# Extra short matmuls on the zero operand at the second x group of the convolution

A Trainium2 kernel in raw Bass, reviewed for correctness before it was run.

## The reference

~~~python
import numpy as np
import jax
import jax.numpy as jnp
def _softmax(x, axis=-1):
    return jax.nn.softmax(x, axis=axis)
def _gelu(x):
    return jax.nn.gelu(x, approximate=True)
def _silu(x):
    return jax.nn.silu(x)
def _sigmoid(x):
    return jax.nn.sigmoid(x)
def _layernorm(x, axis=-1, eps=1e-05):
    m = jnp.mean(x, axis=axis, keepdims=True)
    v = jnp.var(x, axis=axis, keepdims=True)
    return (x - m) / jnp.sqrt(v + eps)
def _scatter_add(tgt, idx, src, axis=0):
    return tgt.at[idx].add(src)
def _segment_sum(src, seg, n):
    return jax.ops.segment_sum(src, seg, n)
kernel_name = 'mk_seq_postln_d1_jaxref_r4_bffffa'
def setup_inputs(seed: int=0):
    np.random.seed(seed)
    _w = jnp.asarray
    def _L0_attn_setup():
        import jax, jax.numpy as jnp
        import numpy as np
        from jax import lax
        BLOCK_LEN = 128
        NEG_INF = -1000000000.0
        key = jax.random.key(seed)
        ks = jax.random.split(key, 8)
        N, L, Dm = (2, 2048, 1024)
        W, H, dh = (256, 16, 64)
        s = lambda fan: 1.0 / np.sqrt(fan)
        return {'inputs': jax.random.normal(ks[0], (N, L, Dm), jnp.float32), 'conv_w': jax.random.normal(ks[1], (3, Dm, 3 * W), jnp.float32) * s(3 * Dm), 'conv_b': jnp.zeros((3 * W,), jnp.float32), 'wq': jax.random.normal(ks[2], (W, H, dh), jnp.float32) * s(W), 'bq': jnp.zeros((H, dh), jnp.float32), 'wk': jax.random.normal(ks[3], (W, H, dh), jnp.float32) * s(W), 'bk': jnp.zeros((H, dh), jnp.float32), 'wv': jax.random.normal(ks[4], (W, H, dh), jnp.float32) * s(W), 'bv': jnp.zeros((H, dh), jnp.float32), 'wo': jax.random.normal(ks[5], (H, dh, W), jnp.float32) * s(H * dh), 'bo': jnp.zeros((W,), jnp.float32), 'proj_w': jax.random.normal(ks[6], (W, Dm), jnp.float32) * s(W), 'proj_b': jnp.zeros((Dm,), jnp.float32)}
    _L0_attn_in = _L0_attn_setup()
    def _L0_ffn_setup():
        import jax, jax.numpy as jnp
        import numpy as np
        MAX_THRESHOLD = 1.0 / 8.0
        SCALING = 32.0 / 16.0
        key = jax.random.key(seed)
        ks = jax.random.split(key, 8)
        B_, S, D, O, E, R = (4, 512, 1024, 1024, 8, 16)
        sd = 1.0 / np.sqrt(D)
        return {'x': jax.random.normal(ks[0], (B_, S, D), jnp.float32), 'W_base': jax.random.normal(ks[1], (O, D), jnp.float32) * sd, 'b_base': jax.random.normal(ks[2], (O,), jnp.float32) * 0.01, 'W_gate': jax.random.normal(ks[3], (E, D), jnp.float32) * sd, 'W_thr': jax.random.normal(ks[4], (1, D), jnp.float32) * sd, 'b_thr': jax.random.normal(ks[5], (1,), jnp.float32) * 0.01, 'A': jax.random.normal(ks[6], (E, R, D), jnp.float32) * sd, 'B': jax.random.normal(ks[7], (O,), jnp.float32)[None, :, None] * jnp.zeros((E, O, R), jnp.float32) + jax.random.normal(jax.random.fold_in(key, 7), (E, O, R), jnp.float32) * (1.0 / np.sqrt(R))}
    _L0_ffn_in = _L0_ffn_setup()
    _d = {'L0_attn_inputs': _L0_attn_in['inputs'], 'L0_attn_conv_w': _L0_attn_in['conv_w'], 'L0_attn_conv_b': _L0_attn_in['conv_b'], 'L0_attn_wq': _L0_attn_in['wq'], 'L0_attn_bq': _L0_attn_in['bq'], 'L0_attn_wk': _L0_attn_in['wk'], 'L0_attn_bk': _L0_attn_in['bk'], 'L0_attn_wv': _L0_attn_in['wv'], 'L0_attn_bv': _L0_attn_in['bv'], 'L0_attn_wo': _L0_attn_in['wo'], 'L0_attn_bo': _L0_attn_in['bo'], 'L0_attn_proj_w': _L0_attn_in['proj_w'], 'L0_attn_proj_b': _L0_attn_in['proj_b'], 'L0_ffn_W_base': _L0_ffn_in['W_base'], 'L0_ffn_b_base': _L0_ffn_in['b_base'], 'L0_ffn_W_gate': _L0_ffn_in['W_gate'], 'L0_ffn_W_thr': _L0_ffn_in['W_thr'], 'L0_ffn_b_thr': _L0_ffn_in['b_thr'], 'L0_ffn_A': _L0_ffn_in['A'], 'L0_ffn_B': _L0_ffn_in['B']}
    _x0 = _d['L0_attn_inputs']
    _d['L0_attn_inputs'] = jax.random.normal(jax.random.fold_in(jax.random.key(seed), 1), (2, 2048, 1024), dtype=_x0.dtype)
    del _x0
    return _d
def reference(L0_attn_inputs, L0_attn_conv_w, L0_attn_conv_b, L0_attn_wq, L0_attn_bq, L0_attn_wk, L0_attn_bk, L0_attn_wv, L0_attn_bv, L0_attn_wo, L0_attn_bo, L0_attn_proj_w, L0_attn_proj_b, L0_ffn_W_base, L0_ffn_b_base, L0_ffn_W_gate, L0_ffn_W_thr, L0_ffn_b_thr, L0_ffn_A, L0_ffn_B):
    def _L0_attn_ref(inputs, conv_w, conv_b, wq, bq, wk, bk, wv, bv, wo, bo, proj_w, proj_b):
        import jax, jax.numpy as jnp
        import numpy as np
        from jax import lax
        BLOCK_LEN = 128
        NEG_INF = -1000000000.0
        N, L, Dm = inputs.shape
        x = lax.conv_general_dilated(inputs, conv_w, window_strides=(1,), padding='SAME', dimension_numbers=('NWC', 'WIO', 'NWC')) + conv_b
        q, k, v = jnp.split(x, 3, axis=-1)
        W_ = q.shape[-1]
        nb = L // BLOCK_LEN
        q = q.reshape(N * nb, BLOCK_LEN, W_)
        k = k.reshape(N * nb, BLOCK_LEN, W_)
        v = v.reshape(N * nb, BLOCK_LEN, W_)
        dh = wq.shape[-1]
        qh = jnp.einsum('btd,dhe->bthe', q, wq) + bq
        kh = jnp.einsum('btd,dhe->bthe', k, wk) + bk
        vh = jnp.einsum('btd,dhe->bthe', v, wv) + bv
        scale = 1.0 / jnp.sqrt(jnp.asarray(dh, qh.dtype))
        scores = jnp.einsum('bqhe,bkhe->bhqk', qh * scale, kh)
        causal = jnp.tril(jnp.ones((BLOCK_LEN, BLOCK_LEN), bool))
        scores = jnp.where(causal, scores, NEG_INF)
        p = jax.nn.softmax(scores, axis=-1)
        o = jnp.einsum('bhqk,bkhe->bqhe', p, vh)
        o = jnp.einsum('bqhe,hed->bqd', o, wo) + bo
        o = o.reshape(N, L, W_)
        return o @ proj_w + proj_b
    def _L0_ffn_ref(x, W_base, b_base, W_gate, W_thr, b_thr, A, B):
        import jax, jax.numpy as jnp
        import numpy as np
        MAX_THRESHOLD = 1.0 / 8.0
        SCALING = 32.0 / 16.0
        base = jnp.einsum('bsd,od->bso', x, W_base) + b_base
        D = x.shape[-1]
        xf = x.reshape(-1, D)
        gate_logits = jax.nn.softmax(xf @ W_gate.T, axis=-1)
        thresholds = jax.nn.sigmoid(xf @ W_thr.T + b_thr) * MAX_THRESHOLD
        adapted = gate_logits - thresholds
        selected = (adapted >= 0).astype(x.dtype)
        weights = adapted * selected
        wsum = jnp.sum(weights, axis=-1, keepdims=True)
        wsum = jnp.where(wsum == 0, jnp.ones_like(wsum), wsum)
        weights = weights / wsum
        h = jnp.einsum('nd,erd->ner', xf, A)
        moe = jnp.einsum('ner,ne,eor->no', h, weights, B) * SCALING
        out = base + moe.reshape(base.shape)
        return out
    x = L0_attn_inputs
    x = _layernorm(x + _L0_attn_ref(x, L0_attn_conv_w, L0_attn_conv_b, L0_attn_wq, L0_attn_bq, L0_attn_wk, L0_attn_bk, L0_attn_wv, L0_attn_bv, L0_attn_wo, L0_attn_bo, L0_attn_proj_w, L0_attn_proj_b), axis=-1)
    x = _layernorm(x + _L0_ffn_ref(x, L0_ffn_W_base, L0_ffn_b_base, L0_ffn_W_gate, L0_ffn_W_thr, L0_ffn_b_thr, L0_ffn_A, L0_ffn_B), axis=-1)
    return x
_drawn_inputs = setup_inputs
def setup_inputs(seed=0):
    import zlib
    import numpy as np
    out = dict(_drawn_inputs(seed))
    spreads = {'L0_attn_conv_b': (0.0, 0.1),
     'L0_attn_bq': (0.0, 0.1),
     'L0_attn_bk': (0.0, 0.8),
     'L0_attn_bv': (0.0, 0.1),
     'L0_attn_bo': (0.0, 0.1),
     'L0_attn_proj_b': (0.0, 0.1)}
    factors = {'L0_ffn_b_base': 8.0}
    for name, (base, spread) in spreads.items():
        noise = np.random.default_rng([zlib.crc32(name.encode()), seed]).standard_normal(out[name].shape)
        drawn = base * np.exp(spread * noise) if base else spread * noise
        out[name] = jnp.asarray(drawn.astype(out[name].dtype))
    for name, factor in factors.items():
        out[name] = (out[name] * factor).astype(out[name].dtype)
    return out
~~~

## The kernel before

This version passed the check below.

Parts that the change does not touch are left out, as marked.

~~~python
import math
from collections import namedtuple
from contextlib import ExitStack
import numpy as np
import concourse.bass as bass
from concourse import mybir
F32 = mybir.dt.float32
F32R = mybir.dt.float32r
ALU = mybir.AluOpType
ACT = mybir.ActivationFunctionType
AX_X = mybir.AxisListType.X
P = 128
BATCH, SEQ, DM = 2, 2048, 1024
TOK = BATCH * SEQ
STAGES = 4
TAPS = 3
WB = 256
HEADS, DH = 16, 64
HE = HEADS * DH
EXPERTS, RANK = 8, 16
ER = EXPERTS * RANK
ST = 512
NST = TOK // ST
ST_SEQ = SEQ // ST
BLK = ST // P
NBLK = TOK // P
CC = DM // P
CF = 3 * WB // P
KC = WB // P
HP = HEADS // 2
XS = 3
WCOLS = DM + ER + EXPERTS + 2
GATE0 = DM + ER
MAIN = 768
TAILW = WCOLS - MAIN
TAIL_PITCH = 512
TAIL_DM = DM - MAIN
BANKS = ((0, 384), (384, MAIN), (MAIN, WCOLS))
QUAD = 4
UT = 1024
UQ = UT // QUAD
NU = TOK // UT
CPG = 2
GRAN = CC // CPG
FP = CF // 2
CHUNK = 2 * 2 * CF * P
ARENA = CC * CHUNK
MASK_ROWS = P // QUAD
MASK_STORES = QUAD
SCRATCH = 20880
SMALL = 80992
SCORE_SMALL = 81152
Phase = namedtuple("Phase", "sync gpsimd scalar vector tensor")
LAST = BANKS[2][1] - BANKS[2][0]
EPS = 1e-5
SCORE_SCALE = 1.0 / 8.0
MASKED = -1e30
LOWEST = -3.0e38
MAX_THRESHOLD, SCALING = 1.0 / 8.0, 2.0
HI, LO = 0, 1
PASSES = ((HI, HI), (HI, LO), (LO, HI))
class AttentionStart:
    V, K, Q = (4, 6), (2, 4), (0, 2)
    WV, WK, WQ, WO = range(4)
    NW = KC * HE
    def __init__(self, ctx, nc):
        def sb(name, shape, dt):
            return ctx.enter_context(nc.sbuf_tensor(name, shape, dt))
        def sem(name):
            return ctx.enter_context(nc.semaphore(name))
        NW, TILE = self.NW, CF * ST
        self.banks = [ctx.enter_context(nc.psum_tensor(f"bank{chr(97 + i)}", [P, ST], F32)) for i in range(8)]
# ... lines 73 to 85 left out
        self.wv_loaded, self.stage_loaded = sem("wv_loaded"), sem("weight_stage_loaded")
        self.w_hi, self.w_lo = sem("attn_w_hi"), sem("attn_w_lo")
        self.zeroed, self.masks = sem("attn_zeroed"), sem("attn_masks")
        self.c_loaded = sem("conv_tile_loaded")
# ... lines 90 to 99 left out
def conv_phase(ctx, nc, xT, conv_w, conv_b, convT, attn, attn_w, q_bias, k_bias, v_bias, o_bias):
    SW = 3
    U = SW * NU
    J = GRAN * U
    ST_E = FP * NU
    n_of = [0, 1, 2, 3, 1, 2, 3, 0, 0, 1, 2, 3]
    CE_FIRST = (4, 28)
    M_COUNT = FP
    WR = 3
    KTAPS = CF * P
    def sweep_of(j):
        return j // (GRAN * NU)
    def ce_index(j):
        if CE_FIRST[0] <= j < GRAN * NU:
            return j - CE_FIRST[0]
        if CE_FIRST[1] <= j < 2 * GRAN * NU:
            return j - CE_FIRST[1] + GRAN * (NU - 1)
        return None
    def ce_source(j):
        n, g = n_of[j // GRAN], j % GRAN
        return GRAN * (n - 1) + g if n else GRAN * (NU - 1) + g
    def pieces(j):
        return [(u, p) for u in range(NU, U) for p in range(FP) if GRAN * u + 6 + p == j]
    def sem(name):
        return ctx.enter_context(nc.semaphore(name))
    w = attn.arena[:].rearrange("p (c i k n) -> p c i k n", c=CC, i=2, k=2)
    craw = attn.craw[:].rearrange("p f n -> p (f n)")
    T = attn.at("x_planes", [P, 2, 3, CPG, UQ], F32, 0)
    XR = CPG * QUAD * (UQ + 1)
    xraws = attn.at("x_raw", [P, 2, XR], F32, 62464)
    ybuf = attn.at("conv_y", [P, TAPS * KTAPS], F32, 53248)
    wraw = [a.rearrange("p (k n) -> p k n", k=TAPS)
            for a in (craw[:, 0:TAPS * KTAPS], attn.stages[:, 0:TAPS * KTAPS], ybuf[:])]
    lbuf = attn.at("conv_l", [P, 2 * QUAD * UQ], F32, 45056)
    xs = attn.at("x_split", [P, XS, 2, 2, CPG, UQ], F32R, 12288)
    mbuf = attn.at("conv_m", [P, 2, 2 * 2 * UQ], F32, 36864)
    mask4 = attn.at("mask_by_phase", [MASK_ROWS, QUAD, P], F32, 78912)
    bias = attn.at("conv_bias", [P, CF], F32, 80960)
    table = attn.at("table_load", [P, 2], F32, SCORE_SMALL + 256)[:]
    HALF = 2 * 2 * UQ
    xraw = [xraws[:, i, :].rearrange("p (c r n) -> p c r n", c=CPG, r=QUAD) for i in range(2)]
    ce = [lbuf[:, i * HALF:(i + 1) * HALF].rearrange("p (k c n) -> p k c n", k=2, c=CPG) for i in range(2)]
    def pair_view(a):
        return a.rearrange("p (f k n) -> p f k n", f=2, k=2)
    m = [pair_view(mbuf[:, i, :]) for i in range(2)] + [pair_view(attn.out[:].rearrange("p f n -> p (f n)"))]
    L = [lbuf[:].rearrange("p (i f k n) -> p i f k n", i=2, f=2, k=2),
         xraws[:, 1, 0:2 * HALF].rearrange("p (i f k n) -> p i f k n", i=2, f=2, k=2)]
    Y = [ybuf[:, 0:2 * HALF].rearrange("p (f n) -> p f n", f=2),
         xraws[:, 0, 0:2 * HALF].rearrange("p (f n) -> p f n", f=2)]
    ce_dram = nc.dram_tensor("ce_scratch", [GRAN * NU, P, 2, CPG, UQ], F32).ap()
    m_dram = nc.dram_tensor("m_scratch", [NU, FP, P, 2, 2, UQ], F32).ap()
    sd_dram = nc.dram_tensor("sd_scratch", [NU, FP, P, 2, 2, UQ], F32).ap()
    acc = [bank[:].rearrange("p (k n) -> p k n", k=2) for bank in attn.banks[0:CF]]
    bias_loaded = sem("conv_bias_loaded")
    w_loaded = [sem(f"conv_w_loaded{i}") for i in range(WR)]
    w_step, w_mix = sem("conv_w_summed"), sem("conv_w_mixed")
    w_hi, w_lo = sem("conv_w_hi"), sem("conv_w_lo")
    x_loaded = [sem(f"x_loaded{i}") for i in range(2)]
    t_loaded = [sem(f"planes_loaded{i}") for i in range(2)]
    x_step, x_mix, x_hi, x_lo = sem("x_step"), sem("x_mixed"), sem("x_hi"), sem("x_lo")
    x_used = sem("x_used")
    first_loaded, first_mix = sem("first_x_loaded"), sem("first_x_mixed")
    first_hi, first_lo = sem("first_x_hi"), sem("first_x_lo")
    first_w_loaded, first_w_hi, first_w_lo = sem("first_w_loaded"), sem("first_w_hi"), sem("first_w_lo")
    WARM = 52
    zeros, warm_ready = attn.arena[:, ARENA - UQ:ARENA], sem("warm_ready")
    FIRST_COLS = slice(0, CF * P // 2), slice(CF * P // 2, CF * P)
    ce_ready, ce_stored = sem("ce_ready"), [sem(f"ce_stored{i}") for i in range(2)]
    acc_done, m_free = sem("conv_acc_done"), sem("conv_m_free")
    m_stored = [sem(f"conv_m_stored{i}") for i in range(M_COUNT)]
    sd_stored = [sem(f"conv_sd_stored{i}") for i in range(M_COUNT)]
    l_loaded = [sem(f"conv_l_loaded{i}") for i in range(2)]
    fin_step = sem("conv_finish_step")
    evac, fin_done = attn.evac, attn.fin_done
    y_stored = attn.y_stored
    stored = attn.stored
    def sync(sp):
        def load_x(j):
            if j >= 2:
                sp.wait_ge(x_mix, j - 1)
                if ce_index(j - 2) is not None:
                    sp.wait_ge(ce_ready, ce_index(j - 2) + 1)
            sp.dma_start(xraw[j % 2], xT[n_of[j // GRAN], j % GRAN]).then_inc(x_loaded[j % 2], 16)
        def load_w(n):
            if n >= WR:
                sp.wait_ge(w_lo, n - WR + 1)
            if n < CC:
                sp.dma_start(wraw[n % WR][:, 0:TAPS:2, :],
                             conv_w[n % CC][:, 0:TAPS:2, :]).then_inc(w_loaded[n % WR], 16)
            else:
                sp.dma_start(wraw[n % WR], conv_w[n % CC]).then_inc(w_loaded[n % WR], 16)
        def load_first_w(h):
            sp.dma_start(wraw[0][:, 0:TAPS:2, FIRST_COLS[h]],
                         conv_w[0][:, 0:TAPS:2, FIRST_COLS[h]]).then_inc(first_w_loaded if h == 0 else w_loaded[0], 16)
        def store_ce(j):
            q = ce_index(j)
            sp.wait_ge(ce_ready, q + 1)
            sp.dma_start(ce_dram[q], ce[q % 2]).then_inc(ce_stored[q % 2], 16)
        def load_planes(j):
            q = ce_source(j)
            sp.wait_ge(x_lo, j - 1)
            sp.wait_ge(ce_stored[q % 2], 16 * (q // 2 + 1))
            sp.dma_start(T[:, j % 2, 0:3:2], ce_dram[q]).then_inc(t_loaded[j % 2], 16)
        def store_sd(u, p):
            e = FP * (u - NU) + p
            sp.wait_ge(fin_done, e + 1)
            sp.dma_start(sd_dram[n_of[u], p], m[p]).then_inc(sd_stored[p], 16)
        def load_l(u, p):
            e = FP * (u - 2 * NU) + p
            if e == 0:
                for i in range(2):
                    sp.wait_ge(ce_stored[i], 16 * GRAN * NU // 2)
                for i in range(M_COUNT):
                    sp.wait_ge(m_stored[i], 16 * NU)
            elif e == 1:
                sp.wait_ge(x_mix, 2 * GRAN * NU)
            else:
                sp.wait_ge(fin_done, ST_E + e - 1)
            sp.wait_ge(sd_stored[p], 16 * (n_of[NU:2 * NU].index(n_of[u]) + 1))
            for i, src in enumerate((sd_dram, m_dram)):
                sp.dma_start(L[e % 2][:, i], src[n_of[u], p]).then_inc(l_loaded[e % 2], 16)
        def store_y(u, p):
            e = FP * (u - 2 * NU) + p
            sp.wait_ge(fin_done, ST_E + e + 1)
            for h in range(2):
                sp.dma_start(convT[2 * n_of[u] + h][:, 2 * p:2 * p + 2, :],
                             Y[e % 2][:, :, h * ST:(h + 1) * ST]).then_inc(y_stored[e % 2], 16)
        def load_attn_w(n):
            if n > attn.WK:
                sp.wait_ge(attn.w_lo, n)
            sp.dma_start(attn.stage, attn_w[n]).then_inc(attn.stage_loaded, 16)
        def load_first_weights():
            sp.wait_ge(w_lo, SW * CC)
            sp.dma_start(craw[:, 0:attn.NW], attn_w[attn.WV]).then_inc(attn.wv_loaded, 16)
            load_attn_w(attn.WK)
        def load_first_tile():
            sp.wait_ge(attn.w_lo, attn.WV + 1)
            sp.wait_ge(y_stored[0], 64)
            sp.wait_ge(y_stored[1], 32)
# ... lines 239 to 254 left out
        for j in range(1, GRAN):
            load_x(j)
            for n in range(CPG * j, CPG * j + CPG):
                load_w(n)
            if j == GRAN - 1:
                sp.dma_start(bias[:], conv_b).then_inc(bias_loaded, 16)
        for j in range(GRAN, 2 * GRAN * NU):
# ... lines 262 to 270 left out
            if 18 <= j < 18 + GRAN:
                for n in range(CPG * (j - 18) + WR, min(CPG * (j - 17) + WR, CC)):
                    load_w(CC + n)
            if 24 <= j < 24 + WR:
# ... lines 275 to 277 left out
        for j in range(2 * GRAN * NU, J):
# ... lines 279 to 282 left out
            if 33 <= j < 33 + GRAN:
                for n in range(CPG * (j - 33) + WR, min(CPG * (j - 32) + WR, CC)):
                    load_w(2 * CC + n)
            if j == 41:
# ... lines 287 to 309 left out
    def gpsimd(pool):
        nc.gpsimd.memset(zeros.bitcast(F32), 0.0).then_inc(warm_ready, 1)
        nc.gpsimd.memset(table, 0.0).then_inc(attn.zeroed, 1)
        nc.gpsimd.memset(mask4[:], 0.0).then_inc(attn.zeroed, 1)
# ... lines 314 to 322 left out
    def scalar(act):
# ... lines 324 to 334 left out
        def split_weights(n):
# ... lines 336 to 338 left out
            else:
                act.wait_ge(w_mix, n - CC + 1)
                wait_used(GRAN * NU * s - GRAN + c // CPG)
            nc.scalar.activation(w[:, c, HI], wraw[n % WR][:, 0:TAPS:2, :], ACT.Copy).then_inc(w_hi, 1)
        def evacuate(u, pieces=range(FP)):
# ... lines 344 to 388 left out
        for j in range(1, J):
            if j < GRAN:
                split_weights(CPG * j)
            if j == GRAN + 1:
                evacuate(0, (0, 1))
            split_x(j)
            if j < GRAN:
                split_weights(CPG * j + 1)
            if j == GRAN + 1:
                evacuate(0, (2,))
            elif j > GRAN + 1 and j % GRAN == 1:
                evacuate(j // GRAN - 1)
            for s in range(1, SW):
                g = j - (GRAN * NU * s - 1)
                if 0 <= g < GRAN:
                    for n in range(CPG * g, CPG * g + CPG):
                        split_weights(CC * s + n)
        split_attn(attn.WV, craw[:, 0:attn.NW], attn.wv_loaded, 16, J - 3)
# ... lines 407 to 414 left out
    def vector(dve):
# ... lines 416 to 475 left out
        def split_weights(n):
            c = n % CC
            dve.wait_ge(w_hi, n + 1)
            nc.vector.tensor_tensor(w[:, c, LO], wraw[n % WR][:, 0:TAPS:2, :], w[:, c, HI].bitcast(F32),
                                    ALU.subtract).then_inc(w_lo, 1)
        def finish_first(u, p):
            e = FP * (u - NU) + p
# ... lines 483 to 487 left out
        def finish_second(u, p, halves=(0, 1)):
            e = FP * (u - 2 * NU) + p
            if 0 in halves:
                dve.wait_ge(evac, FP * u + p + 1)
                if e == 0:
                    dve.wait_ge(w_lo, SW * CC)
                elif e == 1:
                    dve.wait_ge(x_mix, 2 * GRAN * NU)
# ... lines 496 to 521 left out
        def split_attn(n, raw):
            dve.wait_ge(attn.w_hi, n + 1)
            nc.vector.tensor_tensor(attn.w[n][:, LO, :], raw, attn.w[n][:, HI, :].bitcast(F32),
                                    ALU.subtract).then_inc(attn.w_lo, 1)
        def change_weights(j):
            for s in range(1, SW):
# ... lines 528 to 530 left out
                if 0 <= g < GRAN:
                    for c in range(CPG * g, CPG * g + CPG):
                        if WR <= c + 1 < CC:
                            mix_weights(CC * s + c + 1)
# ... lines 535 to 549 left out
        def split_first_weights(h):
            dve.wait_ge(first_w_hi if h == 0 else w_hi, 1)
            nc.vector.tensor_tensor(w[:, 0, LO, :, FIRST_COLS[h]], wraw[0][:, 0:TAPS:2, FIRST_COLS[h]],
                                    w[:, 0, HI, :, FIRST_COLS[h]].bitcast(F32),
                                    ALU.subtract).then_inc(first_w_lo if h == 0 else w_lo, 1)
        mix_first(0)
        split_first_x(0)
        split_first_weights(0)
        split_first_weights(1)
        mix_first(1)
        split_weights(1)
        split_first_x(1)
        mix(1)
        for j in range(1, J):
            early = GRAN < j < 2 * GRAN * NU - 1
            if early:
                mix(j + 1)
            for u, p in pieces(j):
                finish(u, p)
            if j < GRAN:
                split_weights(CPG * j)
            split_x(j)
            if j < GRAN:
                split_weights(CPG * j + 1)
            if not early and j < J - 1:
                mix(j + 1)
            change_weights(j)
        split_attn(attn.WV, craw[:, 0:attn.NW])
        finish(U - 2, 2)
        split_attn(attn.WK, attn.stage)
        for n, (a, b) in enumerate((attn.V, attn.K, attn.Q)):
            dve.wait_ge(attn.c_hi, n + 1)
            nc.vector.tensor_tensor(attn.cs[:, LO, a:b, :], attn.craw[:, a:b, :],
                                    attn.cs[:, HI, a:b, :].bitcast(F32), ALU.subtract).then_inc(attn.c_lo, 1)
        finish_second(U - 1, 0, (0,))
        split_attn(attn.WQ, attn.stage)
        attn.finish_conv = finish_second
    def tensor(pe):
        def products(j, c, f):
            u = j // GRAN
            for k in range(2):
                for i, (a, b) in enumerate(PASSES):
                    last = nc.tensor.matmul(acc[f][:, k, :], w[:, c, a, k, f * P:(f + 1) * P],
                                            xs[:, j % XS, b, k, c % CPG, :], start=(c == 0 and k == 0 and i == 0),
                                            stop=(c == CC - 1 and k == 1 and i == 2), skip_group_check=True)
            if c == CC - 1 and f % 2 == 1:
                last.then_inc(acc_done, 1)
            return last
        def wait_bank(u, f):
            if u > 0 and f % 2 == 0:
                pe.wait_ge(evac, FP * (u - 1) + f // 2 + 1)
        pe.wait_ge(warm_ready, 1)
        for _ in range(WARM):
            nc.tensor.matmul(attn.banks[7][:, 0:UQ], zeros[:, 0:P], zeros, start=True, stop=True)
        for u in range(U):
            for g in range(GRAN):
                j = GRAN * u + g
                chunks = range(CPG * g, CPG * g + CPG)
                if j > 0:
                    pe.wait_ge(x_lo, j + 1)
                if u % NU == 0 and g < GRAN - 1:
                    for c in chunks:
                        if j == 0:
                            pe.wait_ge(first_lo if c == 0 else x_lo, 1)
                        pe.wait_ge(first_w_lo if c == 0 and j == 0 else w_lo,
                                   1 if c == 0 and j == 0 else CC * (u // NU) + c + 1)
                        for f in range(CF):
                            if j == 0 and c == 0 and f == CF // 2:
                                pe.wait_ge(w_lo, 1)
                            if c == 0:
                                wait_bank(u, f)
                            last = products(j, c, f)
                else:
                    if u % NU == 0:
                        pe.wait_ge(w_lo, CC * (u // NU + 1))
                    for f in range(CF):
                        if g == 0:
                            wait_bank(u, f)
                        for c in chunks:
                            last = products(j, c, f)
                if g < GRAN - 1:
                    last.then_inc(x_used, 1)
    return Phase(sync, gpsimd, scalar, vector, tensor)
class FfnStart:
    LAST_TAILS = 2
    def __init__(self, ctx, nc, attn, proj_w, ffn_w, lora_b):
        def sem(name):
            return ctx.enter_context(nc.semaphore(name))
        def parts(a, n):
            return attn.arena[:, a:a + 2 * n].rearrange("p (i n) -> p i n", i=2)
        qk = attn.at("q_and_k", [P, 2, 2, ST], F32, 0)
        self.k, self.q = qk[:, 0, :, :], qk[:, 1, :, :]
        second, kept = attn.start[1], CC - self.LAST_TAILS
        spare = second + 2 * MAIN * CC
        near = (attn.start[attn.WO] - spare) // (2 * TAIL_PITCH)
        tails = [attn.arena[:, spare:spare + near * 2 * TAIL_PITCH].rearrange("p (k i n) -> p k i n", k=near, i=2),
                 attn.at("tail_weights", [P, kept - near, 2, TAIL_PITCH], F32R, 45376),
                 attn.at("last_tail_weights", [P, self.LAST_TAILS, 2, TAIL_PITCH], F32R, 320)]
        self.wp = [parts(attn.start[attn.WV] + 2 * DM * k, DM) for k in range(KC)]
        self.wf = [parts(second + 2 * MAIN * k, MAIN) for k in range(CC)]
        order = [(0, k) for k in range(near)] + [(1, k) for k in range(1, kept - near)] + [(1, 0)]
        order += [(2, k) for k in range(self.LAST_TAILS)]
        self.wt = [tails[n][:, k, :, 0:TAILW] for n, k in order]
        self.wb = parts(attn.start[attn.WO] + 2 * attn.NW, DM)
        wo = attn.start[attn.WO]
        self.x1T = attn.arena[:, wo:wo + 4 * DM].rearrange("p (i h k n) -> p i h k n", i=2, h=2, k=CC)
        self.stage = [attn.stages[:, i * WCOLS:(i + 1) * WCOLS] for i in range(2)]
        self.stage += [attn.at(f"weight_stage{i}", [P, WCOLS], F32, a)[:] for i, a in ((2, 61760), (3, 66432))]
        f = [(ffn_w[k], ((self.wt[k], MAIN, WCOLS), (self.wf[k], 0, MAIN)), WCOLS) for k in range(CC)]
        p = [(proj_w[k], ((self.wp[k], 0, DM),), DM) for k in range(KC)]
        self.weights = [(lora_b, ((self.wb, 0, DM),), DM)] + p + f
        self.AFTER_V, self.AFTER_QK = 1, 1 + KC
        self.AFTER_HEADS = self.AFTER_QK + kept - 1
        self.AFTER_SCORES = len(self.weights) - self.LAST_TAILS
        raw = attn.craw[:].rearrange("p f n -> p (f n)")
        self.xt = raw[:, 0:2 * DM].rearrange("p (i n) -> p i n", i=2)
        self.yr = raw[:, 2 * DM:2 * DM + 2 * KC * P].rearrange("p (i k n) -> p i k n", i=2, k=KC)
        self.ys = attn.at("y_split", [P, 2, 2, KC, P], F32R, 71488)
        self.pb = attn.at("proj_b_rows", [P, DM], F32, 75584)
        self.w_loaded = [sem(f"ffn_w_loaded{i}") for i in range(STAGES)]
        self.w_hi = sem("ffn_w_hi")
        self.w_lo = [sem(f"ffn_w_lo{n}") for n in range(len(self.weights))]
        self.pb_loaded = sem("proj_b_loaded")
        self.x_loaded = [sem(f"x_tile_loaded{i}") for i in range(2)]
# ... lines 674 to 690 left out
        self.first_x1 = attn.bv
        self.banks_of_1 = attn.banks[2], attn.banks[3]
    LN_STEPS = 3
    def split_high(self, nc, n, scale=1.0):
# ... lines 695 to 702 left out
    def project_half(self, nc, i, par, h, bank):
        n = 0
        for kc in range(KC):
            for a, b in PASSES:
                mm = nc.tensor.matmul(bank[:], self.ys[:, par, a, kc, :], self.wp[kc][:, b, h * ST:(h + 1) * ST],
                                      start=(n == 0), stop=(n == 5))
                n += 1
# ... lines 710 to 734 left out
def attention_phase(ctx, nc, convT, attn, yT, ffn, x, y_blocks, proj_b):
    PAIRS = NST * HP
    def sem(name):
        return ctx.enter_context(nc.semaphore(name))
# ... lines 739 to 750 left out
    y = attn.out[:, 0:KC, :]
    ps_y = attn.banks[4:6]
    ps_s = (attn.banks[0], attn.banks[1]), (attn.banks[2], attn.banks[3])
    ps_k, ps_q = (attn.banks[0], attn.banks[2]), (attn.banks[1], attn.banks[3])
    ps_t = (attn.banks[0], attn.banks[1]), (attn.banks[3], attn.banks[6])
    ps_o, ps_v = attn.banks[6:8], (attn.banks[2], attn.banks[7])
    FIRST_KQ = {0: (attn.banks[7], attn.banks[0]), 1: attn.banks[2:4], 2: (attn.banks[5], attn.banks[4])}
    FIRST_V = (attn.banks[6], attn.banks[5], attn.banks[4], attn.banks[7])
# ... lines 759 to 762 left out
    def wo(part, s, cols):
        return w[attn.WO][:, part, :].rearrange("p (k n) -> p k n", k=HP)[:, s, cols]
    w_hi, w_lo = attn.w_hi, attn.w_lo
    c_loaded, c_hi, c_lo = attn.c_loaded, attn.c_hi, attn.c_lo
    v_done, v_ready = sem("v_done"), sem("v_ready")
# ... lines 768 to 777 left out
    V, K, Q = attn.V, attn.K, attn.Q
    STEPS = HP // 2
    LAST_STEP = STEPS - 1
# ... lines 781 to 791 left out
    POOL_SHARE, AFTER_SCORES_SEEN, ROOT_AHEAD = (1, 2, 3, 4, 6, 7), 4, 6
# ... lines 793 to 796 left out
    def sync(sp):
# ... lines 798 to 818 left out
        for n, (src, _, cols) in enumerate(ffn.weights):
            if n == ffn.AFTER_V:
                store(NST - 2)
            if n >= STAGES:
                sp.wait_ge(ffn.w_lo[n - STAGES], 1)
            sp.dma_start(ffn.stage[n % STAGES][:, 0:cols], src).then_inc(ffn.w_loaded[n % STAGES], 16)
        store(NST - 1)
    def gpsimd(pool):
# ... lines 827 to 839 left out
        for n in POOL_SHARE:
# ... lines 841 to 844 left out
            pool.wait_ge(ffn.w_hi, n + 1)
            ffn.split_low(nc.gpsimd, n).then_inc(ffn.w_lo[n], 1)
    def scalar(act):
        def split(parts):
# ... lines 849 to 945 left out
        act.wait_ge(attn.bias_loaded, 64)
        kq_out(0, 0, True)
        kq_out(1, 1, True)
        exp(0, 0)
        exp(1, 1)
        kq_out(2, 2, True)
        kq_out(3, 3)
        act.wait_ge(attn.stage_loaded, 48)
# ... lines 954 to 957 left out
    def vector(dve):
# ... lines 959 to 995 left out
        def split_ffn(n):
            dve.wait_ge(ffn.w_hi, n + 1)
            ffn.split_low(nc.vector, n).then_inc(ffn.w_lo[n], 1)
        def split_b():
            raw, hi, lo = ffn.stage[0][:, 0:DM], ffn.wb[:, HI, :].bitcast(F32), ffn.wb[:, LO, :]
            dve.wait_ge(ffn.w_hi, 1)
            nc.vector.scalar_tensor_tensor(out=lo, in0=raw, scalar=SCALING, in1=hi, op0=ALU.mult,
                                           op1=ALU.subtract).then_inc(ffn.w_lo[0], 1)
        def split_y():
            for i in range(2):
# ... lines 1006 to 1008 left out
        def split_wo():
            dve.wait_ge(w_hi, attn.WO + 1)
            nc.vector.tensor_tensor(w[attn.WO][:, LO, :], attn.stage, w[attn.WO][:, HI, :].bitcast(F32),
                                    ALU.subtract).then_inc(w_lo, 1)
        def last_steps(t):
            a, s = pair(t, HP - 4), HP - 4
# ... lines 1015 to 1019 left out
            heads_out(a + 1, s + 1)
            ffn.add_half(nc, dve, 0, 0, 0, attn.banks[0], first_res)
            ffn.add_half(nc, dve, 0, 0, 1, attn.banks[1], first_res)
            normalize(a + 2, s + 2)
            normalize(a + 3, s + 3)
# ... lines 1025 to 1073 left out
        split_ffn(5)
    def tensor(pe):
        def project_v(n, b, cols, bank):
            i = 0
            for kc in range(KC):
                for a, c in PASSES:
                    last = nc.tensor.matmul(bank[:], cs[:, a, V[0] + kc, b * P:(b + 1) * P], wqkv(attn.WV, c, kc, cols),
                                            start=(i == 0), stop=(i == 5))
                    i += 1
            last.then_inc(v_done, 1)
        def project(weight, part, out, s):
            i = 0
            for kc in range(KC):
                for a, c in PASSES:
                    last = nc.tensor.matmul(out[:], wqkv(weight, a, kc, slice(s * P, (s + 1) * P)),
                                            cs[:, c, part[0] + kc, :], start=(i == 0), stop=(i == 5))
                    i += 1
# ... lines 1091 to 1097 left out
        def make_scores(g, s):
            pe.wait_ge(q_ready, g + 1)
            pe.wait_ge(k_ready, g + 1)
            for b in range(BLK):
                cols = slice(b * P, (b + 1) * P)
                for j in range(2):
                    last = nc.tensor.matmul(ps_s[s % 2][j][:, cols], q[rows(j), s % 2, cols], k[rows(j), s % 2, cols],
                                            start=True, stop=True)
                    if b == BLK - 1:
                        last.then_inc(s_done, 1)
        def transpose_probs(g, s):
            pe.wait_ge(normed, g + 1)
            for j, out in enumerate(ps_t[s % 2]):
                for b in range(BLK):
                    last = nc.tensor.transpose(out[:, b * P:(b + 1) * P], probs[:, s % 2, j * BLK + b, :], ident[:])
                last.then_inc(t_done, 1)
        def weigh_v(g, s, groups):
# ... lines 1115 to 1117 left out
            for b in range(BLK):
                cols = slice(b * P, (b + 1) * P)
                for j in range(2):
                    head = slice((2 * s + j) * DH, (2 * s + j + 1) * DH)
                    last = nc.tensor.matmul(ps_o[s % 2][j * DH:(j + 1) * DH, cols], v[:, b, head],
                                            probsT[s % 2][:, j, cols], start=True, stop=True)
            last.then_inc(o_done, 1)
        def add_out(t, g, s, first):
# ... lines 1126 to 1128 left out
            for m in range(KC):
                for i, (a, c) in enumerate(PASSES):
                    last = nc.tensor.matmul(ps_y[m][:], wo(a, s, slice(m * P, (m + 1) * P)), oT[:, s % 2, c, :],
                                            start=(s == 0 and i == 0), stop=(s == HP - 1 and i == 2))
                if s == HP - 1:
# ... lines 1134 to 1173 left out
        def tile(t):
            for m in range(STEPS):
# ... lines 1176 to 1184 left out
                if is_last(t) and m == STEPS - 2:
                    pe.wait_ge(ffn.y_lo, 1)
                    for n in range(ffn.AFTER_V, ffn.AFTER_QK):
                        pe.wait_ge(ffn.w_lo[n], 1)
                    for h in range(2):
                        pe.wait_ge(masked, 2 * (a + 2) + h + 1)
                        project_block(0, h, attn.banks[h])
                if zero and m == 0:
                    pe.wait_ge(w_lo, attn.WO + 1)
                add_out(t, a, s, zero)
                add_out(t, a + 1, s + 1, zero)
        def last_step(t):
# ... lines 1197 to 1208 left out
            add_out(t, a + 1, s + 1, False)
        pe.wait_ge(w_lo, attn.WV + 1)
        pe.wait_ge(c_lo, 1)
        project_v(0, 0, slice(0, ST), FIRST_V[0])
        pe.wait_ge(w_lo, attn.WK + 1)
        pe.wait_ge(c_lo, 2)
        project(attn.WK, K, FIRST_KQ[0][0], 0)
        pe.wait_ge(w_lo, attn.WQ + 1)
        pe.wait_ge(c_lo, 3)
        pe.wait_ge(attn.evac, FP * (3 * NU - 1) + 1)
# ... lines 1219 to 1233 left out
        last_step(NST - 1)
    return Phase(sync, gpsimd, scalar, vector, tensor)
def ffn_phase(ctx, nc, x, yT, attn, ffn, b_base, b_thr, out):
    def sem(name):
        return ctx.enter_context(nc.semaphore(name))
# ... lines 1239 to 1257 left out
    hT = attn.at("h_weighted_T", [P, 2, P], F32R, 34112)
    ps_a = attn.banks[0:2]
    ps_f = [attn.banks[2:5], attn.banks[5:8]]
    HT0 = BANKS[0][1]
    bias_loaded, bt_ready = sem("ffn_bias_loaded"), sem("thr_b_negated")
# ... lines 1263 to 1277 left out
    GATE_STEPS, FIRST_SLABS = 7, 5
# ... lines 1279 to 1313 left out
    def gpsimd(pool):
# ... lines 1315 to 1334 left out
        pool.wait_ge(ffn.w_hi, 10)
        ffn.split_low(nc.gpsimd, 9).then_inc(ffn.w_lo[9], 1)
        windows(pool, window)
        ffn.inverse_root(nc, pool, NBLK - 1, 1)
# ... lines 1339 to 1371 left out
    def vector(dve):
        def first_norm(i, par, reuse, banks=ps_a, first=False):
            for h in range(2):
                ffn.add_half(nc, dve, i, par, h, banks[h], res[:, 0, :])
            if first:
                dve.wait_ge(ffn.w_hi, 9)
                ffn.split_low(nc.vector, 8).then_inc(ffn.w_lo[8], 1)
            dve.wait_ge(res1_ready, 2 * i + 2)
            if reuse:
# ... lines 1381 to 1383 left out
            if first:
                dve.wait_ge(ffn.w_hi, 11)
                ffn.split_low(nc.vector, 10).then_inc(ffn.w_lo[10], 1)
            ffn.ln_apply(nc, dve, i, 0, res[:, 0, :], x1[par][:], x1_ready)
        def second_sum(i, par):
# ... lines 1389 to 1429 left out
        def gate(i, par):
# ... lines 1431 to 1433 left out
            dve.wait_ge(hg_ready, i + 1)
            nc.vector.tensor_reduce(ngm[:], hg[:, ER:ER + EXPERTS], AX_X, ALU.max, negate=True).then_inc(ngm_ready, 1)
            dve.wait_ge(ge_ready, 2 * i + 2)
            nc.vector.tensor_scalar(den[:, 1:2], den[:, 1:2], 1.0, 1.0 / MAX_THRESHOLD, ALU.add,
# ... lines 1438 to 1483 left out
        last_norm(NBLK - 1, 1)
    def tensor(pe):
        def project(i, par, banks=ps_a):
            pe.wait_ge(y_lo, i + 1)
            if not (isinstance(i, int) and i < 2):
                pe.wait_ge(xT_lo, 2 * i)
            for h in range(2):
                ffn.project_half(nc, i, par, h, banks[h])
        def transpose_x1(i, par):
            pe.wait_ge(x1_ready, i + 1)
            for h in range(2):
                for c in range(4):
                    mm = nc.tensor.transpose(ps_a[h][:, c * P:(c + 1) * P],
                                             x1[par][:, (4 * h + c) * P:(4 * h + c + 1) * P], ident[:])
                mm.then_inc(xT_done, 1)
        def base(i, par, n, kcs):
            a0, b0 = BANKS[n]
            for kc in kcs:
                if n == 2 and isinstance(i, int) and i == 0:
                    pe.wait_ge(ffn.w_lo[ffn.AFTER_QK + kc], 1)
                for k, (a, b) in enumerate(PASSES):
                    weight = wt[kc][:, b, :] if n == 2 else wf[kc][:, b, a0:b0]
                    mm = nc.tensor.matmul(ps_f[par][n][:, 0:b0 - a0], x1T[:, par, a, kc, :], weight,
                                          start=(kc == 0 and k == 0), stop=(n == 2 and kc == CC - 1 and k == 2),
                                          skip_group_check=True)
            if n == 2 and kc == CC - 1:
                mm.then_inc(gate_done, 1)
        def transpose_h(i, par):
            pe.wait_ge(hw_ready, i + 1)
            nc.tensor.matmul(ps_f[par][0][:, HT0:HT0 + P], hw[:], ident[:], is_transpose=True, start=False,
                             stop=True, skip_group_check=True).then_inc(hT_done, 1)
        def experts(i, par, banks=range(len(BANKS))):
            pe.wait_ge(hT_lo, i + 1)
            for n in banks:
                a0, b0 = BANKS[n][0], min(BANKS[n][1], DM)
                for k, (a, b) in enumerate(PASSES):
                    mm = nc.tensor.matmul(ps_f[par][n][:, 0:b0 - a0], hT[:, a, :], wb[:, b, a0:b0],
                                          start=False, stop=(k == 2), skip_group_check=True)
            mm.then_inc(base_done, 1)
        def window(i, par, n):
# ... lines 1524 to 1552 left out
        pe.wait_ge(ffn.y_ready, ffn.Y_COUNT)
        pe.wait_ge(ffn.w_lo[0], 1)
        windows(pe, window)
    return Phase(sync, gpsimd, scalar, vector, tensor)
def build(nc, ins, out):
    convT = nc.dram_tensor("convT_scratch", [NST, P, CF, ST], F32).ap()
    yT = nc.dram_tensor("yT_scratch", [P, KC, TOK], F32).ap()
    with ExitStack() as ctx:
        attn = AttentionStart(ctx, nc)
        ffn = FfnStart(ctx, nc, attn, ins["proj_w"], ins["ffn_w"], ins["lora_b"])
        with ExitStack() as both:
# ... lines 1564 to 1585 left out
            def _(dve):
                conv.vector(dve)
                attention.vector(dve)
                forward.vector(dve)
            @block.tensor
            def _(pe):
                conv.tensor(pe)
                attention.tensor(pe)
                forward.tensor(pe)
class TileColumns:
    def __init__(self, ap, width):
# ... lines 1597 to 1599 left out
def kernel(**inputs):
# ... lines 1601 to 1603 left out
    x = a["L0_attn_inputs"]
    padded = np.zeros((BATCH, DM, SEQ + QUAD), x.dtype)
    padded[:, :, 1:SEQ + 1] = x.transpose(0, 2, 1)
    window = UT + QUAD
# ... lines 1608 to 1615 left out
    ffn_w = np.concatenate([a["L0_ffn_W_base"], a["L0_ffn_A"].reshape(ER, DM), a["L0_ffn_W_gate"],
                            a["L0_ffn_W_thr"], np.zeros((1, DM), x.dtype)]).T
    arrays = {
        "xT": xT.reshape(NU, GRAN, CPG, P, UQ + 1, QUAD).transpose(0, 1, 3, 2, 5, 4),
        "conv_w": a["L0_attn_conv_w"].reshape(TAPS, CC, P, 3 * WB).transpose(1, 2, 0, 3),
        "conv_b": columns(a["L0_attn_conv_b"]),
# ... lines 1622 to 1636 left out
    ins = {k: nc.dram_tensor(f"in_{k}", v.shape, mybir.dt.from_np(v.dtype), kind="ExternalInput").ap() for k, v in arrays.items()}
    out = nc.dram_tensor("out", [NBLK, P, DM], F32, kind="ExternalOutput").ap()
# ... lines 1639 to 1643 left out
~~~

## The change

The convolution already opens with 52 dummy matmuls on a zeroed strip of the weight arena, so that TensorE's clock is up before real work arrives. This version adds eight 64-column dummy matmuls before the products of group `j == 1`, after the x planes and first weight chunk of that group are ready. They reuse the same zeros and the same otherwise idle PSUM bank 7, so no new buffer or semaphore is needed and no result depends on them.

~~~diff
--- before.py
+++ after.py
@@ -160,9 +160,9 @@
     x_used = sem("x_used")
     first_loaded, first_mix = sem("first_x_loaded"), sem("first_x_mixed")
     first_hi, first_lo = sem("first_x_hi"), sem("first_x_lo")
     first_w_loaded, first_w_hi, first_w_lo = sem("first_w_loaded"), sem("first_w_hi"), sem("first_w_lo")
-    WARM = 52
+    WARM, SHORT, SHORT_COLS = 52, 8, 64
     zeros, warm_ready = attn.arena[:, ARENA - UQ:ARENA], sem("warm_ready")
     FIRST_COLS = slice(0, CF * P // 2), slice(CF * P // 2, CF * P)
     ce_ready, ce_stored = sem("ce_ready"), [sem(f"ce_stored{i}") for i in range(2)]
     acc_done, m_free = sem("conv_acc_done"), sem("conv_m_free")
@@ -606,8 +606,13 @@
                 j = GRAN * u + g
                 chunks = range(CPG * g, CPG * g + CPG)
                 if j > 0:
                     pe.wait_ge(x_lo, j + 1)
+                if j == 1:
+                    pe.wait_ge(w_lo, CPG + 1)
+                    for _ in range(SHORT):
+                        nc.tensor.matmul(attn.banks[7][:, 0:SHORT_COLS], zeros[:, 0:P], zeros[:, 0:SHORT_COLS],
+                                         start=True, stop=True)
                 if u % NU == 0 and g < GRAN - 1:
                     for c in chunks:
                         if j == 0:
                             pe.wait_ge(first_lo if c == 0 else x_lo, 1)
~~~

## The check

The check is the build for the chip, then a run in the instruction-level simulator with its race detector on. The run must end, and the outputs must be finite and agree with the reference within bounds. The ways it can end:

A. it passes
B. a data race: two accesses to the same memory (SBUF, PSUM or DRAM) that nothing orders, a PSUM bank conflict among them
C. a semaphore race: a wait that different increments can meet, or an increment or clear that is not ordered with a wait and can change what the wait sees
D. deadlock or hang: instructions wait on each other for ever, whether the build finds the cycle, the simulator stops, or the run times out
E. NaN or inf turns up in an output or on the way
F. wrong values: finite, but they differ from the reference by more than the check allows
G. a read of memory that was never written or still holds another tile's data, or an access out of bounds
H. the build refuses the kernel: no space, an operand or instruction that the hardware rules do not allow, or a check of the builder such as low-precision accumulation
I. the chip stops the program with an error

## The review, before the run

**What the new instructions touch.** Each of the eight matmuls reads `zeros[:, 0:P]` and `zeros[:, 0:SHORT_COLS]`, and writes `attn.banks[7][:, 0:64]`. They run on PE after all products of `j == 0`, behind `x_lo >= 2` and `w_lo >= 3`.

**Waits and counts.** `w_lo` is raised only by VectorE. `split_first_weights(1)` gives 1, `split_weights(1)` gives 2 and `split_weights(2)` gives 3.
- In VectorE's `j = 1` trip, `split_weights(2)` precedes `split_x(1)`, so `x_lo >= 2` already implies `w_lo >= 3`.
- The next existing wait, for `c = 2`, is also `w_lo >= 3`.
- The new wait therefore adds no stall or cycle, and nothing upstream needs a later PE event. Safe.

**Semaphore increments.** The short matmuls carry none. `x_used` and `acc_done` keep their counts. Safe.

**Bank 7.** `acc` uses `attn.banks[0:CF]`, which is banks 0 to 5. Bank 7 is written only by the warm-up during the convolution and is first needed in attention, long after. All these writes are on PE, with `start=True`. Safe.

**Shapes and initialisation.** The stationary operand is 128 by 128 and the moving operand 128 by 64, so the output is 128 by 64. Operands and form are those of the warm-up, with fewer columns. The memset was awaited through `warm_ready`. Safe.

**The zeros themselves: the least trusted place.** `zeros` is `attn.arena[:, ARENA - UQ:ARENA]`, the last 256 elements of the arena. The weight view is `"p (c i k n) -> p c i k n"` with `c = 8`, `i = 2`, `k = 2`, `n = 768`. The strip is therefore `w[:, 7, LO, 1, 512:768]`, which is real weight storage. VectorE's `split_weights(7)` writes it through `w[:, c, LO]`.

VectorE's order is:
- `j = 1`: weights 2, `split_x(1)`, weights 3.
- `j = 2`: weights 4, `split_x(2)`, weights 5.
- `j = 3`: weights 6, `split_x(3)`, weights 7.

The question is what VectorE or its predecessors have learned from PE before the write for chunk 7.
- `split_weights(7)` itself waits only for `w_hi >= 8`, from ScalarE.
- ScalarE's first-sweep weight split needs the DMA load. That load, `load_w(7)`, waits for `w_lo >= 5`. None of this involves PE.
- The link to PE is the reuse of `xs`. With `XS = 3`, group 3 takes the slot of group 0, so `split_x(3)` needs group 0 consumed. That is `x_used >= 1`, raised by the last matmul of `j = 0`. The wait line is not shown, but this is the threshold the ring requires.
- The x loads and mixing recycle on `x_mix` and `x_lo`, again not on PE.

In the earlier version this was enough: every warm-up matmul precedes the last matmul of `j = 0` on PE, so `x_used >= 1` covers all reads of `zeros`. The new matmuls come after that increment. The first increment covering them is `x_used = 2`, at the end of `j = 1`. That is required for `split_x(4)`, which follows `split_weights(7)`.

The PE read at `j = 1` and the VectorE write of `w[:, 7, LO]` at `j = 3` are therefore unordered. In time the eight short matmuls probably finish well before the write, and the bank 7 result is never used, so values should stay correct. A detector working from semaphore ordering should still report a write after an unordered read in SBUF. Only a stronger wait than the ring needs, in the unseen body of `split_x`, would close it.

**Numerics.** The real products, their operands and their accumulation flags are unchanged.

Chances: A 12%, B 82%, C 1%, D 1%, E 1%, F 1%, G 1%, H 1%, I 0%.

Forecast: B

## The result

The version failed with a data race.

~~~text
RaceCondition: Single-core race (core 0)
WRITE(weights) without proper synchronization with prior op READ(weights) which is PE instruction #132, but this WRITE is only synchronized with PE instructions through #124.
Prior Instruction I-4483 :  PE Matmult out=[dt.float32@bankh_set:[[512, 128], [1, 64]]] in=[dt.float32r@weights_set+24320:[[24576, 128], [1, 64]], dt.float32r@weights_set+24320:[[24576, 128], [1, 128]]] start_tensor_calc=True stop_tensor_calc=True tile_size=(128, 128) tile_position=(0, 0) 
Current Instruction I-2109 : DVE TensorTensor wait:S[conv_w_hi]>=8 out=[dt.float32r@weights_set+23040:[[24576, 128], [1, 1536]]] in=[dt.float32@weight_stage_set:[[2324, 128], [1536, 2], [1, 768]], dt.float32@weights_set+21504:[[24576, 128], [1, 1536]]] op=AluOpType.subtract  update:S[conv_w_lo]++1
~~~

## The repair

A later version passed the same check. Against the failing version:

~~~diff
--- before.py
+++ after.py
@@ -604,20 +604,20 @@
         for u in range(U):
             for g in range(GRAN):
                 j = GRAN * u + g
                 chunks = range(CPG * g, CPG * g + CPG)
                 if j > 0:
                     pe.wait_ge(x_lo, j + 1)
                 if j == 1:
                     pe.wait_ge(w_lo, CPG + 1)
                     for _ in range(SHORT):
-                        nc.tensor.matmul(attn.banks[7][:, 0:SHORT_COLS], zeros[:, 0:P], zeros[:, 0:SHORT_COLS],
-                                         start=True, stop=True)
+                        nc.tensor.matmul(attn.banks[7][:, 0:SHORT_COLS], w[:, 0, HI, 0, 0:P],
+                                         w[:, 0, HI, 0, 0:SHORT_COLS], start=True, stop=True)
                 if u % NU == 0 and g < GRAN - 1:
                     for c in chunks:
                         if j == 0:
                             pe.wait_ge(first_lo if c == 0 else x_lo, 1)
                         pe.wait_ge(first_w_lo if c == 0 and j == 0 else w_lo,
                                    1 if c == 0 and j == 0 else CC * (u // NU) + c + 1)
                         for f in range(CF):
                             if j == 0 and c == 0 and f == CF // 2:
                                 pe.wait_ge(w_lo, 1)
~~~

## Why

**The fault.** The short matmuls read storage that is not spare:

`zeros, warm_ready = attn.arena[:, ARENA - UQ:ARENA], sem("warm_ready")`

`CHUNK = 2 * 2 * CF * P` is 3072, so the arena has `CC * CHUNK` = 24576 elements per partition. With `UQ` = 256, `zeros` covers 24320 to 24576. The same arena is viewed as the conv weights, `"p (c i k n) -> p c i k n"`. There `w[:, 7, LO]` starts at 7 × 3072 + 1536 = 23040 and runs 1536 elements, to 24576. The strip is thus the tail of chunk 7's low part.

Both ends appear in the message. The PE read is at `weights_set+24320`. The DVE write is at `weights_set+23040` with 1536 elements and `wait:S[conv_w_hi]>=8`. That wait is `dve.wait_ge(w_hi, n + 1)` for n = 7, so the write is `split_weights(7)`.

**What was ordered.** `split_weights(7)` runs in VectorE's trip `j = 3`, after `split_x(3)`. Its own wait is on ScalarE, and the load behind it recycles on `w_lo`. What VectorE knows of PE by then comes, as far as the printed lines show, through reuse of the slots of `xs`. `XS` is 3, so group 3 overwrites group 0, which needs `x_used >= 1`. That increment sits on the last matmul of `j == 0`.

The numbers agree. Warm-up is 52 matmuls. Group 0 is 2 chunks × 6 values of `f` × 2 × 3 passes = 72. Together they make 124, which is the "#124" the write is synchronized through, if only matmuls are counted. The eight short ones are then #125 to #132, and the reported "#132" is the last of them. They come after the increment VectorE has seen and before the next one, so nothing orders them before the write. The 52 warm-up matmuls precede the increment, which is why the earlier version passed with the same strip.

**The repair.** The two operand lines now read `w[:, 0, HI, 0, 0:P]` and `w[:, 0, HI, 0, 0:SHORT_COLS]`. This cures the race by removing the late read of the strip; it does not merely hide it. The new source is already written and ordered:
- The products of `j == 0`, earlier on PE, read the same columns behind `first_w_lo`.
- VectorE raises `first_w_lo` only after waiting for `first_w_hi`.

The next overwrite shown is ScalarE's split in the second sweep, guarded by `wait_used(GRAN * NU * s - GRAN + c // CPG)`. For s = 1 and c = 0 the argument is 12. The body of `wait_used` is left out, but group 12 is the last first-sweep group to use chunks 0 and 1, and it lies long after `j == 1` on PE.

Bank 7 now receives non-zero sums. The convolution accumulates only in `attn.banks[0:CF]`, and the attention matmuls printed above start their groups with `start`, so these sums feed nothing shown.

**What has nothing to do with it.** `pe.wait_ge(w_lo, CPG + 1)`, `SHORT`, `SHORT_COLS`, the bank and the flags are unchanged by the repair.

**Not settled.** The line carrying the `x_used` wait is left out, so whether it sits on VectorE or reaches it through ScalarE is open. Whether the read would ever really fall after the write is also not shown.

## On a chip

Probably only the checker objects. If VectorE's write came first, the short matmuls would multiply finite weight remainders instead of zeros, and their result in bank 7 is not used by any line shown. This rests on the code as printed; nothing was run on a chip.

## The review in hindsight

The review named the fault and the letter. The deciding step was to work out what the operand called `zeros` is in the other view of the arena: "The strip is therefore `w[:, 7, LO, 1, 512:768]`, which is real weight storage." It then asked which PE event VectorE has seen before writing chunk 7, and found `x_used >= 1`, raised by the last matmul of `j == 0`, just before the new reads.

It inferred that threshold from the three-slot ring, because the wait itself is left out, and said so. The message agrees with it, if its numbers count matmuls. The review could have added the count 52 + 72 = 124 for the last PE instruction known to VectorE, with the short matmuls as the next eight. It did not need that to decide.

The remark that the short matmuls "probably finish well before the write" is a guess about timing that no run above shows. The review rightly did not let it change the forecast.

## What to carry to other kernels

When a change adds a read of a scratch region that an earlier phase borrowed from a larger buffer, compute the region's offsets in every view of that buffer and find its next writer. Then find the last increment of the reader's engine that this writer has seen: a read placed after that increment is not ordered before the write, even if an identical read before it was safe. For dummy work, look for an operand the same engine has already consumed, and check that each later overwrite of it waits for an increment that engine raises after the dummy read.
